# Prologue schedule reworked across the Pool, Scalar, Vector and Tensor engines: tile quantisation, column sums, weight splitting and the order of the stage-1 sums

A Trainium2 kernel in raw Bass, reviewed for correctness before it was run.

## The reference

~~~python
import numpy as np
import jax
import jax.numpy as jnp
def _softmax(x, axis=-1):
    return jax.nn.softmax(x, axis=axis)
def _gelu(x):
    return jax.nn.gelu(x, approximate=True)
def _silu(x):
    return jax.nn.silu(x)
def _sigmoid(x):
    return jax.nn.sigmoid(x)
def _layernorm(x, axis=-1, eps=1e-05):
    m = jnp.mean(x, axis=axis, keepdims=True)
    v = jnp.var(x, axis=axis, keepdims=True)
    return (x - m) / jnp.sqrt(v + eps)
def _scatter_add(tgt, idx, src, axis=0):
    return tgt.at[idx].add(src)
def _segment_sum(src, seg, n):
    return jax.ops.segment_sum(src, seg, n)
kernel_name = 'mk_xattn_ffn_d1_seqx_r4_3669d0'
def setup_inputs(seed: int=0):
    np.random.seed(seed)
    _w = jnp.asarray
    def _rec_inputs():
        import jax
        import jax.numpy as jnp
        _rk = jax.random.key(seed)
        x = -0.000125 + 0.9999 * jax.random.normal(jax.random.fold_in(_rk, 1), (2, 512, 1024), jnp.float32)
        _lenS = 512 - jax.random.randint(jax.random.fold_in(_rk, 7), (2,), 0, max(1, 512 // 4) + 1, jnp.int32)
        _lenS2 = 1024 - jax.random.randint(jax.random.fold_in(_rk, 8), (2,), 0, max(1, 1024 // 4) + 1, jnp.int32)
        _ctx_4096P = jax.random.normal(jax.random.fold_in(_rk, 11), (2, 16, 1024), jnp.float32)
        _ctx_4096c = jax.random.dirichlet(jax.random.fold_in(_rk, 511), 0.3 * jnp.ones((16,), jnp.float32), (2, 1024))
        _ctx_4096t = jnp.einsum('bsk,bkd->bsd', _ctx_4096c, _ctx_4096P)
        _ctx_4096t = _ctx_4096t * jax.lax.rsqrt(jnp.mean(jnp.square(_ctx_4096t)) + 1e-12) * 0.953939
        ctx_4096 = -5.72187e-05 + 0.999849 * (_ctx_4096t + 0.3 * jax.random.normal(jax.random.fold_in(_rk, 611), (2, 1024, 1024), jnp.float32))
        return (x, ctx_4096)
    x, ctx_4096 = _rec_inputs()
    def _L0_xattn_setup():
        import jax, jax.numpy as jnp
        import numpy as np
        QMIN = 0.0
        QMAX = 255.0
        def fake_quant(x, scale, zp):
            s = scale.reshape(())
            z = zp.reshape(())
            q = jnp.clip(jnp.round(x / s + z), QMIN, QMAX)
            return (q - z) * s
        key = jax.random.key(seed)
        k1, k2 = jax.random.split(key)
        B, M, K, N = (4, 512, 1024, 1024)
        x1 = jax.random.normal(k1, (B, M, K), dtype=jnp.float32)
        x2 = jax.random.normal(k2, (B, K, N), dtype=jnp.float32)
        x1_scale = jnp.full((1,), 8.0 / 255.0, dtype=jnp.float32)
        x1_zp = jnp.full((1,), 128.0, dtype=jnp.float32)
        x2_scale = jnp.full((1,), 8.0 / 255.0, dtype=jnp.float32)
        x2_zp = jnp.full((1,), 128.0, dtype=jnp.float32)
        return {'x1': x1, 'x2': x2, 'x1_scale': x1_scale, 'x1_zp': x1_zp, 'x2_scale': x2_scale, 'x2_zp': x2_zp}
    _L0_xattn_all = _L0_xattn_setup()
    _L0_xattn_in = {k: v for k, v in _L0_xattn_all.items() if k in ('x1_scale', 'x1_zp', 'x2_scale', 'x2_zp')}
    del _L0_xattn_all
    def _L0_ffn_setup():
        import jax, jax.numpy as jnp
        import numpy as np
        D_IN = 1024
        D_OUT = 1024
        RANK = 16
        NUM_EXPERTS = 8
        TOP_K = 2
        SCALING = 32.0 / RANK
        key = jax.random.key(seed)
        ks = jax.random.split(key, 6)
        x = jax.random.normal(ks[0], (4, 512, D_IN), dtype=jnp.float32)
        W_base = jax.random.normal(ks[1], (D_OUT, D_IN), dtype=jnp.float32) * (1.0 / np.sqrt(D_IN))
        b_base = jax.random.normal(ks[2], (D_OUT,), dtype=jnp.float32) * 0.01
        W_router = jax.random.normal(ks[3], (NUM_EXPERTS, D_IN), dtype=jnp.float32) * 0.01
        A_stack = jax.random.uniform(ks[4], (NUM_EXPERTS, RANK, D_IN), dtype=jnp.float32, minval=-1.0, maxval=1.0) * (1.0 / np.sqrt(D_IN))
        B_stack = jax.random.normal(ks[5], (NUM_EXPERTS, D_OUT, RANK), dtype=jnp.float32) * 0.02
        return {'x': x, 'W_base': W_base, 'b_base': b_base, 'W_router': W_router, 'A_stack': A_stack, 'B_stack': B_stack}
    _L0_ffn_all = _L0_ffn_setup()
    _L0_ffn_in = {k: v for k, v in _L0_ffn_all.items() if k in ('W_base', 'b_base', 'W_router', 'A_stack', 'B_stack')}
    del _L0_ffn_all
    return {'x': x, 'ctx_4096': ctx_4096, 'L0_xattn_x1_scale': _L0_xattn_in['x1_scale'], 'L0_xattn_x1_zp': _L0_xattn_in['x1_zp'], 'L0_xattn_x2_scale': _L0_xattn_in['x2_scale'], 'L0_xattn_x2_zp': _L0_xattn_in['x2_zp'], 'L0_ffn_W_base': _L0_ffn_in['W_base'], 'L0_ffn_b_base': _L0_ffn_in['b_base'], 'L0_ffn_W_router': _L0_ffn_in['W_router'], 'L0_ffn_A_stack': _L0_ffn_in['A_stack'], 'L0_ffn_B_stack': _L0_ffn_in['B_stack']}
def reference(x, ctx_4096, L0_xattn_x1_scale, L0_xattn_x1_zp, L0_xattn_x2_scale, L0_xattn_x2_zp, L0_ffn_W_base, L0_ffn_b_base, L0_ffn_W_router, L0_ffn_A_stack, L0_ffn_B_stack):
    import jax
    import jax.numpy as jnp
    def _L0_xattn_ref(x1, x2, x1_scale, x1_zp, x2_scale, x2_zp):
        import jax, jax.numpy as jnp
        import numpy as np
        QMIN = 0.0
        QMAX = 255.0
        def fake_quant(x, scale, zp):
            s = scale.reshape(())
            z = zp.reshape(())
            q = jnp.clip(jnp.round(x / s + z), QMIN, QMAX)
            return (q - z) * s
        q1 = fake_quant(x1, x1_scale, x1_zp)
        q2 = fake_quant(x2, x2_scale, x2_zp)
        return jnp.matmul(q1, q2)
    def _L0_ffn_ref(x, W_base, b_base, W_router, A_stack, B_stack):
        import jax, jax.numpy as jnp
        import numpy as np
        D_IN = 1024
        D_OUT = 1024
        RANK = 16
        NUM_EXPERTS = 8
        TOP_K = 2
        SCALING = 32.0 / RANK
        orig_shape = x.shape
        xf = x.reshape(-1, D_IN)
        logits = xf @ W_router.T
        probs = jax.nn.softmax(logits, axis=-1)
        topk_p, topk_i = jax.lax.top_k(probs, TOP_K)
        topk_p = topk_p / jnp.sum(topk_p, axis=-1, keepdims=True)
        combine = jnp.sum(jax.nn.one_hot(topk_i, NUM_EXPERTS, dtype=xf.dtype) * topk_p[..., None], axis=1)
        h = jnp.einsum('nd,erd->ner', xf, A_stack)
        h = h * combine[..., None]
        lora_out = jnp.einsum('ner,eor->no', h, B_stack) * SCALING
        base_out = xf @ W_base.T + b_base
        out = base_out + lora_out
        return out.reshape(orig_shape[:-1] + (D_OUT,))
    x = x + _L0_xattn_ref(_layernorm(x, axis=-1), ctx_4096, L0_xattn_x1_scale, L0_xattn_x1_zp, L0_xattn_x2_scale, L0_xattn_x2_zp)
    x = x + _L0_ffn_ref(_layernorm(x, axis=-1), L0_ffn_W_base, L0_ffn_b_base, L0_ffn_W_router, L0_ffn_A_stack, L0_ffn_B_stack)
    return x
_drawn_inputs = setup_inputs
def setup_inputs(seed=0):
    import zlib
    import numpy as np
    out = dict(_drawn_inputs(seed))
    spreads = {}
    factors = {'L0_ffn_b_base': 64.0,
     'L0_ffn_W_router': 8.0,
     'L0_ffn_A_stack': 8.0,
     'L0_ffn_B_stack': 8.0}
    for name, (base, spread) in spreads.items():
        noise = np.random.default_rng([zlib.crc32(name.encode()), seed]).standard_normal(out[name].shape)
        drawn = base * np.exp(spread * noise) if base else spread * noise
        out[name] = jnp.asarray(drawn.astype(out[name].dtype))
    for name, factor in factors.items():
        out[name] = (out[name] * factor).astype(out[name].dtype)
    return out
~~~

## The kernel before

This version passed the check below.

~~~python
from contextlib import ExitStack
import concourse.bass as bass
from concourse import mybir
P = 128
ALU = mybir.AluOpType
ACT = mybir.ActivationFunctionType
F32 = mybir.dt.float32
F32R = mybir.dt.float32r
F16 = mybir.dt.float16
BF16 = mybir.dt.bfloat16
U8 = mybir.dt.uint8
I32 = mybir.dt.int32
U32 = mybir.dt.uint32
CENTRE = 128.0
EPS = 1e-5
Y_SCALE = 1024.0
AR_FLOOR = 1e-30
EXPONENT = 0x7F800000
RSQRT_SEED = float(0x5F3759DF)
SCALING = 2.0
def xattn_ffn(nc, x, ctx_kv, quant, w_t, bias, ar_t, b_t, out):
    B, S, D = x.shape
    T = B * S // P
    TB = T // B
    K = D // P
    ER = b_t.shape[0]
    EX = 8
    RANK = ER // EX
    AR = ar_t.shape[1] // K
    H = 512
    NH = D // H
    RING = 6
    PAIRS = T // 2
    PPB = TB // 2
    assert ER == P and AR == ER + EX and NH == 2 and D == ctx_kv.shape[1]
    x_tiles = x.rearrange("b (t p) d -> (b t) p d", p=P)
    out_tiles = out.rearrange("b (t p) d -> (b t) p d", p=P)
    ctx_tiles = ctx_kv.rearrange("b (k p) n -> (b k) p n", p=P)
    w_tiles = w_t.rearrange("(k p) n -> k p n", p=P)
    with ExitStack() as stack:
        def sb(name, shape, dt):
            return stack.enter_context(nc.sbuf_tensor(name, shape, dt))
        def sem(name):
            return stack.enter_context(nc.semaphore(name))
        xs = sb("xs", [P, T, D], F32)
        stage = sb("stage", [P, RING, D], F32)
        ctx_u8 = sb("ctx_u8", [P, 3, D], U8)
        a2 = sb("a2", [P, K, D], BF16)
        x_u8 = sb("x_u8", [P, 2, D], U8)
        a1 = sb("a1", [P, 2, D], BF16)
        a1_t = sb("a1_t", [P, 4, K, P], BF16)
        corr = sb("corr", [P, B, D], F32)
        bias_sb = sb("bias_sb", [P, D], F32)
        w_hi = sb("w_hi", [P, K, D], F32R)
        w_lo = sb("w_lo", [P, K, D], F32R)
        ar_hi = sb("ar_hi", [P, K, AR], F16)
        ar_lo = sb("ar_lo", [P, K, AR], F16)
        b_hi = sb("b_hi", [P, D], F32R)
        b_lo = sb("b_lo", [P, D], F32R)
        y = sb("y", [P, K * AR], F32)
        yt_hi = sb("yt_hi", [P, 2, K, P], F32R)
        yt_lo = sb("yt_lo", [P, 2, K, P], F32R)
        yt_hi16 = sb("yt_hi16", [P, K, P], F16)
        yt_lo16 = sb("yt_lo16", [P, K, P], F16)
        hc = sb("hc", [P, ER], F32)
        hct_hi = sb("hct_hi", [P, P], F32R)
        hct_lo = sb("hct_lo", [P, P], F32R)
        ident = sb("ident", [P, P], F32)
        ident16 = sb("ident16", [P, P], BF16)
        ones16 = sb("ones16", [P, P], BF16)
        expert_i = sb("expert_i", [P, ER], I32)
        expert = sb("expert", [P, ER], F32)
        prm = sb("prm", [P, 4], F32)
        inv_s = sb("inv_s", [P, 4], F32)
        con = sb("con", [P, 8], F32)
        bn = sb("bn", [P, 2, 2, 6], F32)
        mv = sb("mv", [P, 2, 2], F32)
        rsq = sb("rsq", [P, 6, 2], F32)
        peak = sb("peak", [P, 2], F32)
        peak_all = sb("peak_all", [P, 2], F32)
        ar_scale = sb("ar_scale", [P, 2], F32)
        ar_undo = sb("ar_undo", [P, 2], F32)
        q_scale = sb("q_scale", [P, T], F32)
        q_bias = sb("q_bias", [P, T], F32)
        rowsum = sb("rowsum", [P, T], F32)
        row_term = sb("row_term", [P, T], F32)
        y_scale = sb("y_scale", [P, 2], F32)
        y_bias = sb("y_bias", [P, 2], F32)
        wait_pad = sb("wait_pad", [P, 1], F32)
        top = sb("top", [P, 8], F32)
        top_i = sb("top_i", [P, 8], U32)
        top_f = sb("top_f", [P, 8], F32)
        gate = sb("gate", [P, 8], F32)
        c1 = sb("c1", [P, ER], F32)
        c2 = sb("c2", [P, ER], F32)
        cw = sb("cw", [P, ER], F32)
        ps = stack.enter_context(nc.psum_tensor("ps", [P, 8, H], F32))
        s12, d1, d2, col_scale, row_scale, k_d1, den_scale = (con[:, i:i + 1] for i in range(7))
        def s1_bank(t):
            return 4 * (t // 2 % 2) + 2 * (t % 2)
        def a1_bank(t):
            return 4 * (t // 2 % 2) + t % 2
        COLSUM_BANKS = slice(6, 8)
        COLSUM_FROM = 5
        OUT_BANK = [0, 4]
        AR_BANK = 2
        HCT = slice(256, 256 + P)
        def yt_banks(t):
            return slice(2, 4) if t == 0 else slice(6, 8)
        quant_in = sem("quant_in")
        x_in = [sem(f"x_in{t}") for t in range(T)]
        stage_in = [sem(f"stage_in{r}") for r in range(RING)]
        ar_in, b_in, bias_in = sem("ar_in"), sem("b_in"), sem("bias_in")
        stored = sem("stored")
        ident_ready, iota_ready = sem("ident_ready"), sem("iota_ready")
        ident16_ready, ones_ready = sem("ident16_ready"), sem("ones_ready")
        consts_ready = sem("consts_ready")
        vec_step = sem("vec_step")
        x_statistics = sem("x_statistics")
        q_scaled = sem("q_scaled")
        x_quantised = sem("x_quantised")
        x_centred = sem("x_centred")
        a1_transposed = sem("a1_transposed")
        a1t_ready = sem("a1t_ready")
        ctx_quantised = sem("ctx_quantised")
        ctx_centred = sem("ctx_centred")
        a2_used = sem("a2_used")
        stage1_done = sem("stage1_done")
        summed = sem("summed")
        colsum_done = sem("colsum_done")
        corr_ready = sem("corr_ready")
        x1_ready = sem("x1_ready")
        row_ready = sem("row_ready")
        w_hi_ready = sem("w_hi_ready")
        w_lo_ready = [sem(f"w_lo_ready{k}") for k in range(K)]
        peak_ready, peak_all_ready, ar_scaled = sem("peak_ready"), sem("peak_all_ready"), sem("ar_scaled")
        ar_hi_ready, ar_lo_ready = sem("ar_hi_ready"), sem("ar_lo_ready")
        b_hi_ready, b_lo_ready = sem("b_hi_ready"), sem("b_lo_ready")
        ln_step = sem("ln_step")
        y_scaled = sem("y_scaled")
        y_ready = sem("y_ready")
        y_transposed = sem("y_transposed")
        yt_hi_ready, yt_lo_ready = sem("yt_hi_ready"), sem("yt_lo_ready")
        yt_hi16_ready, yt_lo16_ready = sem("yt_hi16_ready"), sem("yt_lo16_ready")
        ar_done = sem("ar_done")
        gate_step = sem("gate_step")
        gate_diff = sem("gate_diff")
        gate_exp = sem("gate_exp")
        hc_ready = sem("hc_ready")
        hc_transposed = sem("hc_transposed")
        hct_hi_ready, hct_lo_ready = sem("hct_hi_ready"), sem("hct_lo_ready")
        out_done = sem("out_done")
        bias_added = sem("bias_added")
        def staged(n):
            return stage_in[n % RING], 16 * (n // RING + 1)
        block = stack.enter_context(nc.Block())
        @block.sync
        def _(sp):
            def load_x(t):
                sp.dma_start(xs[:, t, :], x_tiles[t]).then_inc(x_in[t], 16)
            def load_staged(n):
                if n >= RING:
                    m = n - RING
                    if m < B * K:
                        sp.wait_ge(ctx_quantised, m + 1)
                    else:
                        sp.wait_ge(w_hi_ready, m - B * K + 1)
                        sp.wait_ge(w_lo_ready[m - B * K], 1)
                src = ctx_tiles[n] if n < B * K else w_tiles[n - B * K]
                sp.dma_start(stage[:, n % RING, :], src).then_inc(stage_in[n % RING], 16)
            sp.dma_start(prm[:, :], quant.partition_broadcast(P)).then_inc(quant_in, 16)
            load_x(0)
            load_x(1)
            for n in range(4):
                load_staged(n)
            load_x(2)
            load_x(3)
            for n in range(4, K):
                load_staged(n)
            load_x(4)
            load_x(5)
            sp.dma_start(y[:, :], ar_t).then_inc(ar_in, 16)
            load_staged(K)
            load_staged(K + 1)
            load_x(6)
            load_x(7)
            for n in range(K + 2, B * K + 2):
                load_staged(n)
            sp.dma_start(bias_sb[:, :], b_t).then_inc(b_in, 16)
            for n in range(B * K + 2, (B + 1) * K):
                load_staged(n)
            sp.wait_ge(b_hi_ready, 1)
            sp.wait_ge(b_lo_ready, 1)
            sp.dma_start(bias_sb[:, :], bias.partition_broadcast(P)).then_inc(bias_in, 16)
            with sp.Fori(0, T - 1) as t:
                sp.wait_ge(summed, T + t + 1)
                sp.dma_start(out_tiles[t], xs[:, t, :]).then_inc(stored, 16)
            for h in range(NH):
                sp.wait_ge(summed, 2 * T + h)
                sp.dma_start(out_tiles[T - 1][:, h * H:(h + 1) * H],
                             xs[:, T - 1, h * H:(h + 1) * H]).then_inc(stored, 16)
            sp.wait_ge(stored, 16 * (T + 1))
        @block.gpsimd
        def _(pool):
            def quantise_x(t):
                pool.wait_ge(q_scaled, t // 2 + 1)
                if t >= 2:
                    pool.wait_ge(x_centred, t - 1)
                nc.gpsimd.tensor_scalar(x_u8[:, t % 2, :], xs[:, t, :], q_scale[:, t:t + 1],
                                        q_bias[:, t:t + 1], ALU.mult, ALU.add).then_inc(x_quantised, 1)
            def centre_ctx(n):
                pool.wait_ge(ctx_quantised, n + 1)
                if n >= K:
                    pool.wait_ge(a2_used, n - K + 1)
                nc.gpsimd.tensor_scalar(a2[:, n % K, :], ctx_u8[:, n % 3, :], -CENTRE, 1.0,
                                        ALU.add, ALU.mult).then_inc(ctx_centred, 1)
            def add_corr(t):
                pool.wait_ge(summed, t + 1)
                pool.wait_ge(corr_ready, t // TB + 1)
                nc.gpsimd.tensor_tensor(xs[:, t, :], xs[:, t, :], corr[:, t // TB, :], ALU.add).then_inc(x1_ready, 1)
            def split_w(k):
                pool.wait_ge(w_hi_ready, k + 1)
                nc.gpsimd.tensor_tensor(w_lo[:, k, :], stage[:, (B * K + k) % RING, :],
                                        w_hi[:, k, :].bitcast(F32), ALU.subtract).then_inc(w_lo_ready[k], 1)
            def add_bias(t):
                pool.wait_ge(y_ready, t + 1)
                nc.gpsimd.tensor_tensor(xs[:, bass.ds(t, 1), :], xs[:, bass.ds(t, 1), :],
                                        bias_sb[:, :].rearrange("p (o n) -> p o n", o=1),
                                        ALU.add).then_inc(bias_added, 1)
            nc.gpsimd.memset(ident[:, :], 0.0).then_inc(ident_ready, 1)
            pool.wait_ge(ident_ready, 1)
            nc.gpsimd.affine_select(out=ident[:, :], in_=ident[:, :], compare_op=ALU.not_equal, fill=1.0,
                                    base=0, pattern=[[-1, P]], channel_multiplier=1).then_inc(ident_ready, 1)
            nc.gpsimd.iota(expert_i[:, :], pattern=[[1, EX], [0, RANK]], base=0,
                           channel_multiplier=0).then_inc(iota_ready, 1)
            def centre(first, last):
                for n in range(first, last + 1):
                    centre_ctx(n)
            centre(0, 5)
            quantise_x(2)
            quantise_x(3)
            centre(6, 7)
            quantise_x(4)
            quantise_x(5)
            centre(8, 10)
            add_corr(0)
            quantise_x(6)
            quantise_x(7)
            pool.wait_ge(peak_ready, 2)
            nc.gpsimd.partition_all_reduce(peak_all[:, :], peak[:, :], P,
                                           bass.bass_isa.ReduceOp.max).then_inc(peak_all_ready, 1)
            centre(11, 15)
            add_corr(1)
            for k in (0, 1, 2, 3):
                split_w(k)
            add_corr(2)
            for k in (4, 6):
                split_w(k)
            add_corr(3)
            pool.wait_ge(bias_in, 16)
            add_bias(0)
            for t in range(4, T):
                add_corr(t)
            with pool.Fori(1, T) as t:
                add_bias(t)
        @block.scalar
        def _(act):
            def centre_x(t):
                act.wait_ge(x_quantised, t + 1)
                if t >= 2:
                    act.wait_ge(a1_transposed, t - 1)
                nc.scalar.activation(a1[:, t % 2, :], x_u8[:, t % 2, :], ACT.Copy, bias=-CENTRE,
                                     accum_out=rowsum[:, t:t + 1]).then_inc(x_centred, 1)
            def quantise_ctx(n):
                act.wait_ge(*staged(n))
                if n >= 3:
                    act.wait_ge(ctx_centred, n - 2)
                nc.scalar.activation(ctx_u8[:, n % 3, :], stage[:, n % RING, :], ACT.Identity,
                                     bias=prm[:, 3:4], scale=inv_s[:, 2:3]).then_inc(ctx_quantised, 1)
            def make_corr(b):
                act.wait_ge(colsum_done, b + 1)
                nc.scalar.activation(corr[:, b, :].rearrange("p (h n) -> p h n", h=NH),
                                     ps[:, COLSUM_BANKS, :], ACT.Identity,
                                     scale=col_scale).then_inc(corr_ready, 1)
            def split_ar():
                act.wait_ge(ar_scaled, 1)
                raw = y[:, :].rearrange("p (k c) -> p k c", c=AR)
                nc.scalar.activation(ar_hi[:, :, 0:ER], raw[:, :, 0:ER], ACT.Identity,
                                     scale=ar_scale[:, 0:1]).then_inc(ar_hi_ready, 1)
                nc.scalar.activation(ar_hi[:, :, ER:AR], raw[:, :, ER:AR], ACT.Identity,
                                     scale=ar_scale[:, 1:2]).then_inc(ar_hi_ready, 1)
            def split_w(k):
                act.wait_ge(*staged(B * K + k))
                nc.scalar.activation(w_hi[:, k, :], stage[:, (B * K + k) % RING, :],
                                     ACT.Copy).then_inc(w_hi_ready, 1)
            def make_y(t, p, first=False):
                act.wait_ge(y_scaled, t + 1)
                if first:
                    act.wait_ge(ar_lo_ready, 2)
                else:
                    act.wait_ge(y_transposed, t)
                nc.scalar.activation(y[:, 0:D], xs[:, t, :], ACT.Identity, bias=y_bias[:, p:p + 1],
                                     scale=y_scale[:, p:p + 1]).then_inc(y_ready, 1)
            def split_yt(t, p, banks):
                act.wait_ge(y_transposed, t + 1)
                nc.scalar.activation(yt_hi[:, p, :, :].rearrange("p (h k) c -> p h (k c)", h=2),
                                     ps[:, banks, :], ACT.Copy).then_inc(yt_hi_ready, 1)
                act.wait_ge(yt_hi_ready, t + 1)
                nc.scalar.activation(yt_hi16[:, :, :], yt_hi[:, p, :, :].bitcast(F32), ACT.Copy,
                                     scale=Y_SCALE).then_inc(yt_hi16_ready, 1)
            def gate_weight(t):
                act.wait_ge(gate_diff, t + 1)
                nc.scalar.activation(gate[:, 1:2], gate[:, 0:1], ACT.Exp,
                                     scale=ar_undo[:, 1:2]).then_inc(gate_exp, 1)
            def split_hct(t):
                act.wait_ge(hc_transposed, t + 1)
                nc.scalar.activation(hct_hi[:, :], ps[:, AR_BANK, HCT], ACT.Copy).then_inc(hct_hi_ready, 1)
            act.wait_ge(consts_ready, 1)
            act.wait_ge(quant_in, 16)
            def quantise(first, last):
                for n in range(first, last + 1):
                    quantise_ctx(n)
            quantise(0, 2)
            centre_x(0)
            centre_x(1)
            quantise(3, 7)
            centre_x(2)
            centre_x(3)
            quantise(8, 9)
            make_corr(0)
            centre_x(4)
            centre_x(5)
            quantise(10, 12)
            centre_x(6)
            centre_x(7)
            quantise(13, 15)
            split_ar()
            split_w(0)
            split_w(1)
            split_w(2)
            make_y(0, 0, first=True)
            make_corr(1)
            act.wait_ge(b_in, 16)
            nc.scalar.activation(b_hi[:, :], bias_sb[:, :], ACT.Copy).then_inc(b_hi_ready, 1)
            split_yt(0, 0, yt_banks(0))
            split_w(3)
            split_w(4)
            split_w(5)
            gate_weight(0)
            make_y(1, 1)
            split_w(6)
            split_hct(0)
            split_w(7)
            split_yt(1, 1, yt_banks(1))
            def tile(t, p):
                make_y(t + 1, 1 - p)
                gate_weight(t)
                split_hct(t)
                split_yt(t + 1, 1 - p, yt_banks(1))
            with act.Fori(0, (T - 2) // 2) as i:
                tile(2 * i + 1, 1)
                tile(2 * i + 2, 0)
            gate_weight(T - 1)
            split_hct(T - 1)
        @block.vector
        def _(dve):
            steps = [0]
            def then(ins):
                steps[0] += 1
                ins.then_inc(vec_step, 1)
                dve.wait_ge(vec_step, steps[0])
            LN_LINKS = 13
            def statistics(t, p):
                nc.vector.bn_stats(bn[:, p, 0, :], xs[:, t, 0:H])
                return nc.vector.bn_stats(bn[:, p, 1, :], xs[:, t, H:D])
            def layernorm_steps(p, n, link):
                nc.vector.memset(wait_pad[:, :], 0.0)
                for j in range(n):
                    last = nc.vector.bn_aggr(mv[:, p + j, :], bn[:, p + j, :, :].rearrange("p a b -> p (a b)"))
                link(last)
                var = mv[:, p:p + n, 1]
                half, v, g, f, r = (rsq[:, i, p:p + n] for i in range(5))
                nc.vector.tensor_scalar(half, var, EPS, 0.5, ALU.add, ALU.mult)
                link(nc.vector.tensor_scalar(v, var, EPS, None, ALU.add))
                link(nc.vector.tensor_scalar(v.bitcast(I32), v.bitcast(I32), 1, None, ALU.logical_shift_right))
                link(nc.vector.tensor_scalar(r.bitcast(I32), v.bitcast(I32), -1.0, RSQRT_SEED,
                                             ALU.mult, ALU.add))
                link(nc.vector.tensor_tensor(g, half, r, ALU.mult))
                link(nc.vector.tensor_tensor(f, g, r, ALU.mult))
                nc.vector.scalar_tensor_tensor(out=g, in0=f, scalar=-1.5, in1=g, op0=ALU.add, op1=ALU.mult)
                link(nc.vector.scalar_tensor_tensor(out=r, in0=f, scalar=-1.5, in1=r, op0=ALU.add, op1=ALU.mult))
                link(nc.vector.tensor_tensor(f, g, r, ALU.mult))
                link(nc.vector.scalar_tensor_tensor(out=r, in0=f, scalar=-1.5, in1=r, op0=ALU.add, op1=ALU.mult))
                link(nc.vector.tensor_tensor(f, r, r, ALU.mult))
                link(nc.vector.tensor_tensor(f, f, half, ALU.mult))
                link(nc.vector.scalar_tensor_tensor(out=r, in0=f, scalar=-1.5, in1=r, op0=ALU.add, op1=ALU.mult))
                return r
            def statistics_x(t):
                dve.wait_ge(x_in[t], 16)
                statistics(t, t % 2).then_inc(x_statistics, 1)
            def scale_x(t):
                dve.wait_ge(x_statistics, t + 2)
                minus_r = layernorm_steps(0, 2, then)
                nc.vector.tensor_scalar(q_scale[:, t:t + 2], minus_r, -1.0, inv_s[:, 0:1], ALU.mult, ALU.mult)
                then(nc.vector.tensor_tensor(rsq[:, 5, :], mv[:, :, 0], minus_r, ALU.mult))
                nc.vector.tensor_scalar(q_bias[:, t:t + 2], rsq[:, 5, :], inv_s[:, 0:1], prm[:, 1:2],
                                        ALU.mult, ALU.add).then_inc(q_scaled, 1)
            def quantise_x(t):
                dve.wait_ge(q_scaled, t // 2 + 1)
                nc.vector.tensor_scalar(x_u8[:, t % 2, :], xs[:, t, :], q_scale[:, t:t + 1],
                                        q_bias[:, t:t + 1], ALU.mult, ALU.add).then_inc(x_quantised, 1)
            def take_a1t(t):
                dve.wait_ge(a1_transposed, t + 1)
                if t >= 4:
                    dve.wait_ge(stage1_done, t - 3)
                nc.vector.tensor_copy(a1_t[:, t % 4, :, :].rearrange("p k c -> p (k c)"),
                                      ps[:, a1_bank(t), :].bitcast(BF16)).then_inc(a1t_ready, 1)
            def sum_x1(t):
                dve.wait_ge(stage1_done, t + 1)
                dve.wait_ge(x_quantised, t + 1)
                nc.vector.scalar_tensor_tensor(
                    out=xs[:, t, :].rearrange("p (h n) -> p h n", h=NH),
                    in0=ps[:, s1_bank(t):s1_bank(t) + 2, :], scalar=s12,
                    in1=xs[:, t, :].rearrange("p (h n) -> p h n", h=NH),
                    op0=ALU.mult, op1=ALU.add).then_inc(summed, 1)
            def make_row_term(t):
                dve.wait_ge(x_centred, t + 1)
                nc.vector.tensor_scalar(row_term[:, t:t + 1], rowsum[:, t:t + 1], k_d1, row_scale,
                                        ALU.add, ALU.mult).then_inc(row_ready, 1)
            def scale_y(t, p, first=False):
                n = [0]
                def link(ins):
                    n[0] += 1
                    ins.then_inc(ln_step, 1)
                    dve.wait_ge(ln_step, t * LN_LINKS + n[0])
                dve.wait_ge(x1_ready, t + 1)
                if not first:
                    dve.wait_ge(y_ready, t - 1)
                link(statistics(t, p))
                minus_r = layernorm_steps(p, 1, link)
                assert n[0] == LN_LINKS, n
                nc.vector.tensor_scalar(y_scale[:, p:p + 1], minus_r, -1.0, None, ALU.mult)
                nc.vector.tensor_tensor(y_bias[:, p:p + 1], mv[:, p, 0:1], minus_r,
                                        ALU.mult).then_inc(y_scaled, 1)
            def find_peaks():
                dve.wait_ge(ar_in, 16)
                raw = y[:, :].rearrange("p (k c) -> p k c", c=AR)
                nc.vector.tensor_reduce(peak[:, 0:1], raw[:, :, 0:ER], mybir.AxisListType.XY, ALU.max,
                                        apply_absolute_value=True).then_inc(peak_ready, 1)
                nc.vector.tensor_reduce(peak[:, 1:2], raw[:, :, ER:AR], mybir.AxisListType.XY, ALU.max,
                                        apply_absolute_value=True).then_inc(peak_ready, 1)
            def scale_ar():
                dve.wait_ge(peak_all_ready, 1)
                then(nc.vector.tensor_scalar(peak_all[:, :], peak_all[:, :], AR_FLOOR, None, ALU.max))
                then(nc.vector.tensor_scalar(peak_all[:, :].bitcast(I32), peak_all[:, :].bitcast(I32),
                                             EXPONENT, None, ALU.bitwise_and))
                nc.vector.tensor_scalar(ar_undo[:, :], peak_all[:, :], 1.0 / Y_SCALE, None, ALU.mult)
                then(nc.vector.reciprocal(ar_scale[:, :], peak_all[:, :]))
                nc.vector.tensor_scalar(den_scale, ar_scale[:, 0:1], Y_SCALE / SCALING, None,
                                        ALU.mult).then_inc(ar_scaled, 1)
            def split_ar():
                dve.wait_ge(ar_hi_ready, 2)
                raw = y[:, :].rearrange("p (k c) -> p k c", c=AR)
                for cols, i in ((slice(0, ER), 0), (slice(ER, AR), 1)):
                    nc.vector.scalar_tensor_tensor(out=ar_lo[:, :, cols], in0=raw[:, :, cols],
                                                   scalar=ar_scale[:, i:i + 1], in1=ar_hi[:, :, cols],
                                                   op0=ALU.mult, op1=ALU.subtract).then_inc(ar_lo_ready, 1)
            def split_w(k):
                dve.wait_ge(w_hi_ready, k + 1)
                nc.vector.tensor_tensor(w_lo[:, k, :], stage[:, (B * K + k) % RING, :],
                                        w_hi[:, k, :].bitcast(F32), ALU.subtract).then_inc(w_lo_ready[k], 1)
            def split_yt(t, p, banks):
                def halves(a):
                    return a.rearrange("p (h k) c -> p h (k c)", h=2)
                dve.wait_ge(yt_hi_ready, t + 1)
                nc.vector.tensor_tensor(halves(yt_lo[:, p, :, :]), ps[:, banks, :],
                                        halves(yt_hi[:, p, :, :].bitcast(F32)),
                                        ALU.subtract).then_inc(yt_lo_ready, 1)
                dve.wait_ge(yt_hi16_ready, t + 1)
                nc.vector.scalar_tensor_tensor(out=halves(yt_lo16[:, :, :]), in0=ps[:, banks, :],
                                               scalar=Y_SCALE, in1=halves(yt_hi16[:, :, :]),
                                               op0=ALU.mult, op1=ALU.subtract).then_inc(yt_lo16_ready, 1)
            GATE_LINKS = 8
            def gate_tile(t):
                n = [0]
                def link(ins):
                    n[0] += 1
                    ins.then_inc(gate_step, 1)
                    dve.wait_ge(gate_step, t * GATE_LINKS + n[0])
                logits = ps[:, AR_BANK, ER:AR]
                dve.wait_ge(ar_done, t + 1)
                nc.vector.memset(wait_pad[:, :], 0.0)
                link(nc.vector.max(top[:, :], logits))
                nc.vector.tensor_tensor(gate[:, 0:1], top[:, 1:2], top[:, 0:1], ALU.subtract).then_inc(gate_diff, 1)
                link(nc.vector.max_index(top_i[:, :], top[:, :], logits))
                link(nc.vector.tensor_copy(top_f[:, :], top_i[:, :]))
                dve.wait_ge(gate_exp, t + 1)
                link(nc.vector.tensor_scalar(gate[:, 2:3], gate[:, 1:2], 1.0, den_scale, ALU.add, ALU.mult))
                link(nc.vector.reciprocal(gate[:, 3:4], gate[:, 2:3]))
                link(nc.vector.tensor_scalar(gate[:, 4:5], gate[:, 1:2], gate[:, 3:4], None, ALU.mult))
                nc.vector.tensor_scalar(c1[:, :], expert[:, :], top_f[:, 0:1], gate[:, 3:4],
                                        ALU.is_equal, ALU.mult)
                link(nc.vector.tensor_scalar(c2[:, :], expert[:, :], top_f[:, 1:2], gate[:, 4:5],
                                             ALU.is_equal, ALU.mult))
                link(nc.vector.tensor_tensor(cw[:, :], c1[:, :], c2[:, :], ALU.add))
                nc.vector.tensor_tensor(hc[:, :], ps[:, AR_BANK, 0:ER], cw[:, :],
                                        ALU.mult).then_inc(hc_ready, 1)
                assert n[0] == GATE_LINKS
            def split_hct(t):
                dve.wait_ge(hct_hi_ready, t + 1)
                nc.vector.tensor_tensor(hct_lo[:, :], ps[:, AR_BANK, HCT], hct_hi[:, :].bitcast(F32),
                                        ALU.subtract).then_inc(hct_lo_ready, 1)
            def sum_out(t, p, h0, h1):
                nc.vector.scalar_tensor_tensor(
                    out=xs[:, t, h0 * H:h1 * H].rearrange("p (h n) -> p h n", n=H),
                    in0=ps[:, OUT_BANK[p] + h0:OUT_BANK[p] + h1, :],
                    scalar=row_term[:, bass.ds(t, 1)],
                    in1=xs[:, t, h0 * H:h1 * H].rearrange("p (h n) -> p h n", n=H),
                    op0=ALU.add, op1=ALU.add).then_inc(summed, 1)
            nc.vector.memset(ones16[:, :], 1.0).then_inc(ones_ready, 1)
            dve.wait_ge(quant_in, 16)
            nc.vector.reciprocal(inv_s[:, 0:1], prm[:, 0:1])
            then(nc.vector.reciprocal(inv_s[:, 2:3], prm[:, 2:3]))
            nc.vector.tensor_tensor(s12, prm[:, 0:1], prm[:, 2:3], ALU.mult)
            nc.vector.tensor_scalar(d1, prm[:, 1:2], -1.0, CENTRE, ALU.mult, ALU.add)
            then(nc.vector.tensor_scalar(d2, prm[:, 3:4], -1.0, CENTRE, ALU.mult, ALU.add))
            nc.vector.tensor_tensor(col_scale, d1, s12, ALU.mult)
            nc.vector.tensor_tensor(row_scale, d2, s12, ALU.mult)
            nc.vector.tensor_scalar(k_d1, d1, float(D), None, ALU.mult).then_inc(consts_ready, 1)
            dve.wait_ge(consts_ready, 1)
            dve.wait_ge(ident_ready, 2)
            nc.vector.tensor_copy(ident16[:, :], ident[:, :]).then_inc(ident16_ready, 1)
            dve.wait_ge(iota_ready, 1)
            then(nc.vector.tensor_copy(expert[:, :], expert_i[:, :]))
            statistics_x(0)
            statistics_x(1)
            scale_x(0)
            quantise_x(0)
            quantise_x(1)
            take_a1t(0)
            take_a1t(1)
            statistics_x(2)
            statistics_x(3)
            scale_x(2)
            statistics_x(4)
            statistics_x(5)
            take_a1t(2)
            take_a1t(3)
            scale_x(4)
            statistics_x(6)
            statistics_x(7)
            sum_x1(0)
            sum_x1(1)
            scale_x(6)
            take_a1t(4)
            take_a1t(5)
            find_peaks()
            sum_x1(2)
            sum_x1(3)
            scale_ar()
            take_a1t(6)
            take_a1t(7)
            scale_y(0, 0, first=True)
            split_ar()
            sum_x1(5)
            sum_x1(4)
            split_yt(0, 0, yt_banks(0))
            scale_y(1, 1, first=True)
            gate_tile(0)
            split_w(5)
            split_hct(0)
            sum_x1(6)
            sum_x1(7)
            dve.wait_ge(b_hi_ready, 1)
            nc.vector.tensor_tensor(b_lo[:, :], bias_sb[:, :], b_hi[:, :].bitcast(F32),
                                    ALU.subtract).then_inc(b_lo_ready, 1)
            split_w(7)
            scale_y(2, 0)
            split_yt(1, 1, yt_banks(1))
            for t in range(T):
                make_row_term(t)
            dve.wait_ge(row_ready, T)
            def tile(t, p, scale=True, split=True):
                gate_tile(t)
                split_hct(t)
                dve.wait_ge(out_done, t)
                dve.wait_ge(bias_added, t)
                sum_out(t - 1, 1 - p, 0, NH)
                if scale:
                    scale_y(t + 2, p)
                if split:
                    split_yt(t + 1, 1 - p, yt_banks(1))
            with dve.Fori(0, (T - 4) // 2) as i:
                tile(2 * i + 1, 1)
                tile(2 * i + 2, 0)
            tile(T - 3, 1)
            tile(T - 2, 0, scale=False)
            tile(T - 1, 1, scale=False, split=False)
            dve.wait_ge(bias_added, T)
            for h in range(NH):
                dve.wait_ge(out_done, T + h)
                sum_out(T - 1, 1, h, h + 1)
        @block.tensor
        def _(pe):
            def transpose_a1(t):
                pe.wait_ge(x_centred, t + 1)
                if t >= 4:
                    pe.wait_ge(summed, t - 3)
                bank = ps[:, a1_bank(t), :].bitcast(BF16)
                for k in range(K):
                    last = nc.tensor.transpose(bank[:, k * P:(k + 1) * P], a1[:, t % 2, k * P:(k + 1) * P],
                                               ident16[:, :])
                last.then_inc(a1_transposed, 1)
            def stage1(q, between):
                b, first = q // PPB, q % PPB == 0
                def product(k, t):
                    pe.wait_ge(ctx_centred, b * K + k + 1)
                    for h in range(NH):
                        ins = nc.tensor.matmul(ps[:, s1_bank(t) + h, :], a1_t[:, t % 4, k, :],
                                               a2[:, k, h * H:(h + 1) * H], start=k == 0, stop=k == K - 1)
                    if k == K - 1:
                        ins.then_inc(stage1_done, 1)
                    return ins
                ahead = 0 if first else 4
                pe.wait_ge(a1t_ready, 2 * q + 2)
                for k in range(ahead):
                    product(k, 2 * q)
                if not first:
                    pe.wait_ge(corr_ready, b + 1)
                for k in range(K):
                    if k >= ahead:
                        product(k, 2 * q)
                    last = product(k, 2 * q + 1)
                    if not first and k < K - 1:
                        last.then_inc(a2_used, 1)
                    if k in between:
                        between[k]()
                    if first and k >= COLSUM_FROM:
                        for kk in range(0 if k == COLSUM_FROM else k, k + 1):
                            for h in range(NH):
                                last = nc.tensor.matmul(ps[:, COLSUM_BANKS.start + h, :], ones16[:, :],
                                                        a2[:, kk, h * H:(h + 1) * H],
                                                        start=kk == 0, stop=k == K - 1)
                        if k == K - 1:
                            last.then_inc(colsum_done, 1)
                if not first:
                    nc.tensor.ldweights(ident16[:, :]).then_inc(a2_used, 1)
            def transpose_y(t, banks):
                pe.wait_ge(y_ready, t + 1)
                for k in range(K):
                    last = nc.tensor.transpose(ps[:, banks.start + k // 4, (k % 4) * P:(k % 4 + 1) * P],
                                               y[:, k * P:(k + 1) * P], ident[:, :])
                last.then_inc(y_transposed, 1)
            def transpose_hc(t):
                pe.wait_ge(hc_ready, t + 1)
                nc.tensor.transpose(ps[:, AR_BANK, HCT], hc[:, :], ident[:, :]).then_inc(hc_transposed, 1)
            def narrow(t):
                pe.wait_ge(yt_hi16_ready, t + 1)
                dst = ps[:, AR_BANK, 0:AR]
                for k in range(K):
                    nc.tensor.matmul(dst, yt_hi16[:, k, :], ar_hi[:, k, :], start=k == 0, stop=False)
                    nc.tensor.matmul(dst, yt_hi16[:, k, :], ar_lo[:, k, :], start=False, stop=False)
                pe.wait_ge(yt_lo16_ready, t + 1)
                for k in range(K):
                    last = nc.tensor.matmul(dst, yt_lo16[:, k, :], ar_hi[:, k, :], start=False, stop=k == K - 1)
                last.then_inc(ar_done, 1)
            def lora(t, p):
                pe.wait_ge(hct_lo_ready, t + 1)
                for part, rhs in ((hct_hi, b_hi), (hct_hi, b_lo), (hct_lo, b_hi)):
                    for h in range(NH):
                        nc.tensor.matmul(ps[:, OUT_BANK[p] + h, :], part[:, :], rhs[:, h * H:(h + 1) * H],
                                         start=False, stop=False)
            def main(t, p, between, first=False, last=False):
                out_ps = OUT_BANK[p]
                pe.wait_ge(yt_lo_ready, t + 1)
                for k in range(K):
                    if first:
                        pe.wait_ge(w_lo_ready[k], 1)
                    hi, lo = yt_hi[:, p, k, :], yt_lo[:, p, k, :]
                    start, stop = k == 0, k == K - 1
                    for part, rhs in ((hi, w_hi), (hi, w_lo), (lo, w_hi)):
                        for h in range(NH):
                            ins = nc.tensor.matmul(ps[:, out_ps + h, :], part, rhs[:, k, h * H:(h + 1) * H],
                                                   start=start and part is hi and rhs is w_hi,
                                                   stop=stop and part is lo)
                            if stop and part is lo and (last or h == NH - 1):
                                ins.then_inc(out_done, 1)
                    if k in between:
                        between[k]()
            pe.wait_ge(ident16_ready, 1)
            pe.wait_ge(ones_ready, 1)
            transpose_a1(0)
            transpose_a1(1)
            stage1(0, {4: lambda: transpose_a1(2), 5: lambda: transpose_a1(3)})
            stage1(1, {2: lambda: transpose_a1(4), 4: lambda: transpose_a1(5)})
            stage1(2, {3: lambda: transpose_a1(6), 4: lambda: transpose_a1(7)})
            pe.wait_ge(ident_ready, 2)
            def first_y():
                pe.wait_ge(summed, TB + 2)
                transpose_y(0, yt_banks(0))
            stage1(3, {2: first_y})
            def second_y():
                pe.wait_ge(summed, T)
                transpose_y(1, yt_banks(1))
            pe.wait_ge(ar_lo_ready, 2)
            pe.wait_ge(yt_lo16_ready, 1)
            narrow(0)
            main(0, 0, {3: lambda: transpose_hc(0), 5: second_y,
                        6: lambda: (pe.wait_ge(b_lo_ready, 1), lora(0, 0))}, first=True)
            def tile(t, p):
                narrow(t)
                pe.wait_ge(summed, T + t - 1)
                main(t, p, {2: lambda: transpose_hc(t), 3: lambda: transpose_y(t + 1, yt_banks(1)),
                            5: lambda: lora(t, p)})
            with pe.Fori(0, (T - 2) // 2) as i:
                tile(2 * i + 1, 1)
                tile(2 * i + 2, 0)
            last = T - 1
            narrow(last)
            pe.wait_ge(summed, T + last - 1)
            main(last, 1, {2: lambda: transpose_hc(last), 5: lambda: lora(last, 1)}, last=True)
def kernel(x, ctx_4096, L0_xattn_x1_scale, L0_xattn_x1_zp, L0_xattn_x2_scale, L0_xattn_x2_zp,
           L0_ffn_W_base, L0_ffn_b_base, L0_ffn_W_router, L0_ffn_A_stack, L0_ffn_B_stack):
    import numpy as np
    import concourse.bacc as bacc
    from concourse.bass_utils import run_bass_kernel_spmd as run
    D = x.shape[-1]
    experts, rank, _ = L0_ffn_A_stack.shape
    ar = np.concatenate([np.reshape(L0_ffn_A_stack, (experts * rank, D)), np.asarray(L0_ffn_W_router)])
    ar = np.transpose(np.reshape(ar.T, (D // P, P, experts * rank + experts)), (1, 0, 2))
    arrays = {
        "x": x, "ctx_kv": ctx_4096,
        "quant": np.concatenate([np.reshape(v, (1,)) for v in (L0_xattn_x1_scale, L0_xattn_x1_zp,
                                                               L0_xattn_x2_scale, L0_xattn_x2_zp)]),
        "w_t": np.transpose(L0_ffn_W_base), "bias": L0_ffn_b_base,
        "ar_t": np.reshape(ar, (P, -1)),
        "b_t": np.reshape(np.transpose(L0_ffn_B_stack, (0, 2, 1)), (experts * rank, D)),
    }
    arrays = {name: np.ascontiguousarray(a) for name, a in arrays.items()}
    nc = bacc.Bacc("TRN2", target_bir_lowering=False, num_devices=1)
    args = {name: nc.dram_tensor(f"in_{name}", a.shape, mybir.dt.from_np(a.dtype), kind="ExternalInput").ap()
            for name, a in arrays.items()}
    args["out"] = nc.dram_tensor("out_dram", x.shape, F32, kind="ExternalOutput").ap()
    xattn_ffn(nc, **args)
    result = run(nc, [{f"in_{name}": a for name, a in arrays.items()}], core_ids=[0])
    return result.results[0]["out_dram"]
~~~

## The change

The change shortens the stretch between stage 1 and the steady feed-forward loop by moving work between engines. Quantisation of the last two x tiles goes from Pool to the Vector engine, and Pool takes all low-half weight splits but the last. The first column sum runs along with stage 1 from k = 0, and the Scalar engine runs a small Copy early to warm up. The Vector engine's row terms, bias split, stage-1 sums and first gate are reordered so that each runs when its input is ready.

~~~diff
--- before.py
+++ after.py
@@ -100,9 +100,8 @@
             return 4 * (t // 2 % 2) + 2 * (t % 2)
         def a1_bank(t):
             return 4 * (t // 2 % 2) + t % 2
         COLSUM_BANKS = slice(6, 8)
-        COLSUM_FROM = 5
         OUT_BANK = [0, 4]
         AR_BANK = 2
         HCT = slice(256, 256 + P)
         def yt_banks(t):
@@ -241,22 +240,19 @@
             quantise_x(3)
             centre(6, 7)
             quantise_x(4)
             quantise_x(5)
-            centre(8, 10)
+            centre(8, 11)
             add_corr(0)
-            quantise_x(6)
-            quantise_x(7)
+            centre(12, 13)
             pool.wait_ge(peak_ready, 2)
             nc.gpsimd.partition_all_reduce(peak_all[:, :], peak[:, :], P,
                                            bass.bass_isa.ReduceOp.max).then_inc(peak_all_ready, 1)
-            centre(11, 15)
+            centre(14, 15)
             add_corr(1)
-            for k in (0, 1, 2, 3):
+            for k in range(K - 1):
                 split_w(k)
             add_corr(2)
-            for k in (4, 6):
-                split_w(k)
             add_corr(3)
             pool.wait_ge(bias_in, 16)
             add_bias(0)
             for t in range(4, T):
@@ -314,17 +310,19 @@
                                      scale=ar_undo[:, 1:2]).then_inc(gate_exp, 1)
             def split_hct(t):
                 act.wait_ge(hc_transposed, t + 1)
                 nc.scalar.activation(hct_hi[:, :], ps[:, AR_BANK, HCT], ACT.Copy).then_inc(hct_hi_ready, 1)
+            act.wait_ge(ones_ready, 1)
+            nc.scalar.activation(gate[:, 0:1], ones16[:, 0:1], ACT.Copy)
             act.wait_ge(consts_ready, 1)
             act.wait_ge(quant_in, 16)
             def quantise(first, last):
                 for n in range(first, last + 1):
                     quantise_ctx(n)
-            quantise(0, 2)
+            quantise(0, 1)
             centre_x(0)
             centre_x(1)
-            quantise(3, 7)
+            quantise(2, 7)
             centre_x(2)
             centre_x(3)
             quantise(8, 9)
             make_corr(0)
@@ -334,24 +332,21 @@
             centre_x(6)
             centre_x(7)
             quantise(13, 15)
             split_ar()
-            split_w(0)
-            split_w(1)
-            split_w(2)
+            for k in range(5):
+                split_w(k)
+            make_corr(1)
             make_y(0, 0, first=True)
-            make_corr(1)
             act.wait_ge(b_in, 16)
             nc.scalar.activation(b_hi[:, :], bias_sb[:, :], ACT.Copy).then_inc(b_hi_ready, 1)
             split_yt(0, 0, yt_banks(0))
-            split_w(3)
-            split_w(4)
             split_w(5)
+            split_w(6)
             gate_weight(0)
+            split_w(7)
             make_y(1, 1)
-            split_w(6)
             split_hct(0)
-            split_w(7)
             split_yt(1, 1, yt_banks(1))
             def tile(t, p):
                 make_y(t + 1, 1 - p)
                 gate_weight(t)
@@ -406,8 +401,10 @@
                 nc.vector.tensor_scalar(q_bias[:, t:t + 2], rsq[:, 5, :], inv_s[:, 0:1], prm[:, 1:2],
                                         ALU.mult, ALU.add).then_inc(q_scaled, 1)
             def quantise_x(t):
                 dve.wait_ge(q_scaled, t // 2 + 1)
+                if t >= 2:
+                    dve.wait_ge(x_centred, t - 1)
                 nc.vector.tensor_scalar(x_u8[:, t % 2, :], xs[:, t, :], q_scale[:, t:t + 1],
                                         q_bias[:, t:t + 1], ALU.mult, ALU.add).then_inc(x_quantised, 1)
             def take_a1t(t):
                 dve.wait_ge(a1_transposed, t + 1)
@@ -553,34 +550,35 @@
             sum_x1(1)
             scale_x(6)
             take_a1t(4)
             take_a1t(5)
-            find_peaks()
+            quantise_x(6)
+            quantise_x(7)
             sum_x1(2)
             sum_x1(3)
-            scale_ar()
+            find_peaks()
             take_a1t(6)
             take_a1t(7)
+            scale_ar()
             scale_y(0, 0, first=True)
             split_ar()
             sum_x1(5)
             sum_x1(4)
-            split_yt(0, 0, yt_banks(0))
-            scale_y(1, 1, first=True)
-            gate_tile(0)
-            split_w(5)
-            split_hct(0)
-            sum_x1(6)
-            sum_x1(7)
+            for t in range(T):
+                make_row_term(t)
             dve.wait_ge(b_hi_ready, 1)
             nc.vector.tensor_tensor(b_lo[:, :], bias_sb[:, :], b_hi[:, :].bitcast(F32),
                                     ALU.subtract).then_inc(b_lo_ready, 1)
+            split_yt(0, 0, yt_banks(0))
+            sum_x1(7)
+            gate_tile(0)
+            scale_y(1, 1, first=True)
+            split_hct(0)
             split_w(7)
+            sum_x1(6)
+            dve.wait_ge(row_ready, T)
+            split_yt(1, 1, yt_banks(1))
             scale_y(2, 0)
-            split_yt(1, 1, yt_banks(1))
-            for t in range(T):
-                make_row_term(t)
-            dve.wait_ge(row_ready, T)
             def tile(t, p, scale=True, split=True):
                 gate_tile(t)
                 split_hct(t)
                 dve.wait_ge(out_done, t)
@@ -610,9 +608,9 @@
                 for k in range(K):
                     last = nc.tensor.transpose(bank[:, k * P:(k + 1) * P], a1[:, t % 2, k * P:(k + 1) * P],
                                                ident16[:, :])
                 last.then_inc(a1_transposed, 1)
-            def stage1(q, between):
+            def stage1(q, between, colsum_from=0):
                 b, first = q // PPB, q % PPB == 0
                 def product(k, t):
                     pe.wait_ge(ctx_centred, b * K + k + 1)
                     for h in range(NH):
@@ -634,10 +632,10 @@
                     if not first and k < K - 1:
                         last.then_inc(a2_used, 1)
                     if k in between:
                         between[k]()
-                    if first and k >= COLSUM_FROM:
-                        for kk in range(0 if k == COLSUM_FROM else k, k + 1):
+                    if first and k >= colsum_from:
+                        for kk in range(0 if k == colsum_from else k, k + 1):
                             for h in range(NH):
                                 last = nc.tensor.matmul(ps[:, COLSUM_BANKS.start + h, :], ones16[:, :],
                                                         a2[:, kk, h * H:(h + 1) * H],
                                                         start=kk == 0, stop=k == K - 1)
@@ -690,16 +688,16 @@
             pe.wait_ge(ident16_ready, 1)
             pe.wait_ge(ones_ready, 1)
             transpose_a1(0)
             transpose_a1(1)
-            stage1(0, {4: lambda: transpose_a1(2), 5: lambda: transpose_a1(3)})
+            stage1(0, {5: lambda: transpose_a1(2), 6: lambda: transpose_a1(3)})
             stage1(1, {2: lambda: transpose_a1(4), 4: lambda: transpose_a1(5)})
-            stage1(2, {3: lambda: transpose_a1(6), 4: lambda: transpose_a1(7)})
+            stage1(2, {3: lambda: transpose_a1(6), 4: lambda: transpose_a1(7)}, colsum_from=5)
             pe.wait_ge(ident_ready, 2)
             def first_y():
                 pe.wait_ge(summed, TB + 2)
                 transpose_y(0, yt_banks(0))
-            stage1(3, {2: first_y})
+            stage1(3, {3: first_y})
             def second_y():
                 pe.wait_ge(summed, T)
                 transpose_y(1, yt_banks(1))
             pe.wait_ge(ar_lo_ready, 2)
~~~

## The check

The check is the build for the chip, then a run in the instruction-level simulator with its race detector on. The run must end, and the outputs must be finite and agree with the reference within bounds. The ways it can end:

A. it passes
B. a data race: two accesses to the same memory (SBUF, PSUM or DRAM) that nothing orders, a PSUM bank conflict among them
C. a semaphore race: a wait that different increments can meet, or an increment or clear that is not ordered with a wait and can change what the wait sees
D. deadlock or hang: instructions wait on each other for ever, whether the build finds the cycle, the simulator stops, or the run times out
E. NaN or inf turns up in an output or on the way
F. wrong values: finite, but they differ from the reference by more than the check allows
G. a read of memory that was never written or still holds another tile's data, or an access out of bounds
H. the build refuses the kernel: no space, an operand or instruction that the hardware rules do not allow, or a check of the builder such as low-precision accumulation
I. the chip stops the program with an error

## The review, before the run

**`summed` and the residual tiles (least trusted).** `add_corr(t)` on Pool waits `pool.wait_ge(summed, t + 1)`, then reads and writes `xs[:, t, :]`. The count names a tile only if the sums run in tile order. The new Vector order is 0, 1, 2, 3, 5, 4, 7, 6.

- Tiles 4 and 5: `summed` = 5 means tile 5 is done and tile 4 is not. Pool first passes `pool.wait_ge(bias_in, 16)`. SP issues that load only after `b_lo_ready`, and `b_lo` follows `sum_x1(4)` on Vector. This pair is ordered.
- Tiles 6 and 7: in the old code `b_lo` also followed `sum_x1(6)` and `sum_x1(7)`, so `bias_in` covered them too. Now `b_lo` stands before `split_yt(0, ...)`, ahead of both sums. `sum_x1(7)` raises `summed` to 7, and `add_corr(6)` waits for exactly 7. `sum_x1(6)` comes only after `gate_tile(0)`, `scale_y(1, 1, first=True)`, `split_hct(0)` and `split_w(7)`.

No other wait closes the gap:
- Pool's remaining waits before `add_corr(6)` are `w_hi_ready` up to 7, `y_ready` 1, `corr_ready` 2 and `bias_in`. None follows `sum_x1(6)`.
- Vector's waits before `sum_x1(6)` need only `x1_ready` 2, so they do not put it after `add_corr(6)` either.

Both instructions read and write all of `xs[:, 6, :]`. A rough timeline has Pool doing five further 1024-wide operations after its last split, so `add_corr(6)` may land later in practice. Both are additions, so values could look right. Timing is not an ordering, and a happens-before detector should report this pair. It is a data race, not a semaphore race: all `summed` increments come from Vector in program order, so 7 always means `sum_x1(7)`. `add_corr(7)` waits for 8 and is safe.

**`x_quantised` from two engines.** Vector adds 1–2, Pool 3–6, Vector 7–8. `quantise_x(6)` follows `take_a1t(5)`, which waits `a1_transposed` 6. That implies `x_centred` 6 and so `x_quantised` 6, so Pool's last increment is ordered first. The added `x_centred, t - 1` wait protects `x_u8[:, 0]` from `centre_x(4)`. Safe.

**Column sums.** With `colsum_from=0`, pair 0 uses banks 6–7, still untouched. Each k gives one `kk`, with `start=kk == 0`. Pair 2 keeps 5: `transpose_a1(7)` at k = 4 waits `summed` 4, so tile 3 has left banks 6–7. `make_corr` is waited for before tiles 3 and 7 write there. Safe.

**Other PSUM banks.**
- `first_y` writes banks 2–3 after `summed` 6, which covers tile 5.
- `main(0)` writes banks 0–1 after `yt_lo_ready`, which follows `sum_x1(4)`.
- `second_y` waits `summed` 8, so banks 6–7 are free, and so are 4–5 for `main(1)`.
- `lora(0, 0)` waits `hct_lo_ready` before `narrow(1)` reuses bank 2.

**Weights.** Pool does k = 0..6 and Vector k = 7, each on its own semaphore. The loads of n = 22 and 23 wait on splits 0 and 1, before which Pool has no circular wait. Safe.

**Deadlock.**
- Pool centres 12–13 before `peak_ready`. The Tensor engine needs 13 centred tiles to reach `transpose_a1(7)`, and `find_peaks` needs only pair 1. No cycle.
- `sum_x1(6)` needs `hc_transposed` at k = 3 and `w_hi_ready` 8. The Tensor engine waits for that sum only at k = 5. No cycle.
- `scale_y` still runs 0, 1, 2, so the 13 links per tile match.

**Warm-up write.** `gate[:, 0:1]` is written by Scalar after `ones_ready`. Vector overwrites it after many later Scalar completions. Safe.

**Row terms and numerics.** `make_row_term` waits `x_centred` 8, which needs nothing later on Vector. The arithmetic formulas are unchanged, and no shape or dtype looks illegal.

Chances: A 12%, B 79%, C 3%, D 2%, E 0.5%, F 2%, G 0.5%, H 0.5%, I 0.5%.

Forecast: B

## The result

The version failed with a data race.

~~~text
RaceCondition: Single-core race (core 0)
READ(xs) without proper synchronization with prior op WRITE(xs) which is Pool instruction #46, but this READ is only synchronized with Pool instructions through #37.
Prior Instruction I-235 :  PL TensorTensor wait:S[corr_ready]>=2 out=[dt.float32@xs_set+6144:[[8192, 128], [1, 1024]]] in=[dt.float32@xs_set+6144:[[8192, 128], [1, 1024]], dt.float32@corr_set+1024:[[2048, 128], [1, 1024]]] op=AluOpType.add  update:S[x1_ready]++1
Current Instruction I-783 : DVE TensorScalarPtr wait:S[x_quantised]>=7 out=[dt.float32@xs_set+6144:[[8192, 128], [1, 1024]]] in=[dt.float32@ps_set+2048:[[4096, 128], [1, 1024]], dt.float32@con_set:[[8, 128], [1, 1]], dt.float32@xs_set+6144:[[8192, 128], [1, 1024]]] op0=AluOpType.mult reverse0=False op1=AluOpType.add reverse1=False apply_transpose=False is_tensor_scalar_addr=False is_scalar_tensor_tensor=True is_tensor_tensor_scan=False negate_second_output=False  update:S[summed]++1
~~~

## The repair

A later version passed the same check. Against the failing version:

~~~diff
--- before.py
+++ after.py
@@ -561,20 +561,20 @@
             scale_ar()
             scale_y(0, 0, first=True)
             split_ar()
+            sum_x1(4)
             sum_x1(5)
-            sum_x1(4)
             for t in range(T):
                 make_row_term(t)
             dve.wait_ge(b_hi_ready, 1)
             nc.vector.tensor_tensor(b_lo[:, :], bias_sb[:, :], b_hi[:, :].bitcast(F32),
                                     ALU.subtract).then_inc(b_lo_ready, 1)
             split_yt(0, 0, yt_banks(0))
+            sum_x1(6)
+            gate_tile(0)
             sum_x1(7)
-            gate_tile(0)
             scale_y(1, 1, first=True)
             split_hct(0)
             split_w(7)
-            sum_x1(6)
             dve.wait_ge(row_ready, T)
             split_yt(1, 1, yt_banks(1))
             scale_y(2, 0)
~~~

## Which parts matter

Each of these was run through the same check:

- only the part of the repair at lines 564 to 565 (from `sum_x1(5)`) of the failing version: failed with a data race, as before
- only the part of the repair at lines 572 to 573 (from `sum_x1(7)`) of the failing version: failed with a data race, as before
- only the part of the repair at lines 577 to 577 (from `sum_x1(6)`) of the failing version: deadlocked ("DeadlockException: Deadlock detected! / simulate(): machine quiescent with 9 timeline(s) still parked — deadlock: /   core 0 I-1630: parked on SemWait { wait: SyncWait { sync_type: semaphore, id: 135, ant_name: Some("summed"), wait_mode: sem_ge_imm, wait_value: Some(8), wait_reg: None }, receive_overhead_ns: 12 }")
- the repair without its part at lines 564 to 565 (from `sum_x1(5)`) of the failing version: passed the check
- the repair without its part at lines 572 to 573 (from `sum_x1(7)`) of the failing version: deadlocked ("DeadlockException: Deadlock detected! / simulate(): machine quiescent with 9 timeline(s) still parked — deadlock: /   core 0 I-1630: parked on SemWait { wait: SyncWait { sync_type: semaphore, id: 135, ant_name: Some("summed"), wait_mode: sem_ge_imm, wait_value: Some(8), wait_reg: None }, receive_overhead_ns: 12 }")
- the repair without its part at lines 577 to 577 (from `sum_x1(6)`) of the failing version: failed with a data race, as before

## Why

`summed` is one counter, and Pool reads it as a tile index. `add_corr(t)` waits `pool.wait_ge(summed, t + 1)` and then reads and writes `xs[:, t, :]`. Unless another chain orders the two, that is only right if the sum that brings the counter to t + 1 leaves tile t finished.

The Vector order was 0, 1, 2, 3, 5, 4, 6, 7, and the change made it 0, 1, 2, 3, 5, 4, 7, 6. `sum_x1(7)` now stands right after `split_yt(0, 0, yt_banks(0))`, and `sum_x1(6)` comes after four more calls. So `summed` = 7 is raised by tile 7. `add_corr(6)` waits for exactly 7, passes, and works on tile 6 while `sum_x1(6)` is still to come.

The message shows this pair. `xs_set+6144` is 6 × 1024, so it is tile 6 on both sides. The Vector operand `ps_set+2048` is bank 4, which is `s1_bank(6)`. In the simulator the Pool write was the prior operation, so `add_corr(6)` ran ahead of the sum it was meant to follow.

Nothing puts the Vector instruction after that Pool write either. The latest Pool result that reaches Vector goes through the Tensor engine. `main(0, ...)` waits `w_lo_ready[k]` for k up to 3 before `transpose_hc(0)`, and `split_hct(0)` on Vector depends on that transpose. After `split_w(3)`, up to and including `add_corr(6)`, Pool issues nine instructions besides its waits: splits 4, 5 and 6, `add_corr` 2 and 3, `add_bias(0)`, and `add_corr` 4, 5 and 6. The message's 46 and 37 differ by nine, which fits, though the tool's numbering base is not shown.

Before the change `sum_x1(6)` preceded `sum_x1(7)`, so the count named the right tile. Both also preceded `b_lo`, so Pool's `bias_in` wait covered them. The change reversed the sums and moved `b_lo` ahead of both.

The cure is one move written as two parts. Lines 572 to 573 put `sum_x1(6)` before `gate_tile(0)` and `sum_x1(7)` after it. Line 577 deletes the late `sum_x1(6)`. Now 7 means tile 6 and 8 means tile 7. This orders the accesses; it does not merely silence the checker. The repair without lines 564 to 565 passed, so these two parts are enough.

Neither half works alone:
- Lines 572 to 573 alone leave the late `sum_x1(6)` as a second call. Nothing orders that call with `add_corr(6)`, and the race stays.
- Line 577 alone removes tile 6's sum, so `summed` stops at 7. On the Tensor engine `second_y` waits for 8 at k = 5 of `main(0, ...)`, ahead of `transpose_y(1, ...)`. On Vector the next increment of `summed` is a `sum_out` in the tile loop, after `split_yt(1, 1, ...)`. That split needs the Scalar half of the same split, which waits for the transpose. The Tensor engine thus waits for Vector, and Vector, through Scalar, for the Tensor engine.

Lines 564 to 565 swap tiles 4 and 5 and are not needed. `b_lo` follows `sum_x1(4)`, and Pool waits `bias_in` before `add_corr(4)`. The swap makes the count correct without that longer chain.

The evidence does not settle whether the two accesses overlapped in time, or whether the output values would have been wrong. `add_corr(7)` also waits for 8, and the deadlock message does not name the engine of the instruction it lists.

## On a chip

It could do harm on a chip: both instructions read and write all of tile 6, so if they overlap, one addend (the correction or the attention product) can be lost with no error. If one wholly precedes the other, the two additions give the same sum apart from rounding. This rests on the code and on the Trainium skill's "Trainium Architecture — The Big Picture", which says engines run in parallel, ordered only by semaphores, and calls unsynchronised concurrent access a real hazard; no chip run is shown.

## The review in hindsight

The review was right in letter, tile and instruction pair. The deciding step was to write out the new order of the sums and ask what each value of `summed` stands for: "`sum_x1(7)` raises `summed` to 7, and `add_corr(6)` waits for exactly 7." It then separated the harmless swap from the harmful one. Tiles 4 and 5 are covered by `bias_in` because `b_lo` follows `sum_x1(4)`; tiles 6 and 7 lost that cover when `b_lo` moved up. The run without the 4/5 part of the repair, which passed, bears this out.

Two side remarks were weak. The rough timeline had it that `add_corr(6)` "may land later in practice"; the report lists the Pool write as the prior operation. The ground it gave counts Pool's five operations and does not name the waits in `split_hct(0)` and `split_w(7)`, which stand before `sum_x1(6)` on Vector.

It also said Vector's waits "need only `x1_ready` 2". The chain through `pe.wait_ge(w_lo_ready[k], 1)` and `transpose_hc(0)` reaches further into Pool, to `split_w(3)`. That is still short of `add_corr(6)`, so the conclusion held.

## What to carry to other kernels

When a change reorders producers that share one counting semaphore, write down which item each count now stands for, and compare it with every consumer that uses the count as an index. An out-of-order pair may be safe only through a longer chain, as tiles 4 and 5 were through `bias_in`; when an instruction in such a chain moves, check again every pair it covered. When moving an instruction, apply the insertion and the deletion together: here one half alone kept the race and the other half alone deadlocked.
